# A change to a kernel

A Trainium2 kernel in Tile for eight cores. Each change is traced through the code before it is run; then its result is given, and at the end why.

## The inputs

From the reference program:

~~~python
kernel_name = 'mk_flamingo_gated_d1_seqx_r8_1c1614'
~~~

The reference program's inputs, by name, type and shape, before any split over the cores:

~~~text
x: bfloat16 [64, 128, 128]
ctx_512: bfloat16 [64, 77, 64]
g_xattn: bfloat16 [1]
g_ffn: bfloat16 [1]
L0_xattn_Wq: bfloat16 [128, 128]
L0_xattn_bq: bfloat16 [128]
L0_xattn_Wk: bfloat16 [64, 128]
L0_xattn_bk: bfloat16 [128]
L0_xattn_Wv: bfloat16 [64, 128]
L0_xattn_bv: bfloat16 [128]
L0_xattn_Wo: bfloat16 [128, 128]
L0_xattn_bo: bfloat16 [128]
L0_ffn_Wg: bfloat16 [128, 8]
L0_ffn_bg: bfloat16 [8]
L0_ffn_W1: bfloat16 [8, 128, 512]
L0_ffn_b1: bfloat16 [8, 512]
L0_ffn_W2: bfloat16 [8, 512, 128]
L0_ffn_b2: bfloat16 [8, 128]
~~~

## The kernel

This version passes the check below. Lines that stand in the diff are not repeated here, as marked.

~~~python
import numpy as np
import ml_dtypes
from concourse import mybir
AF = mybir.ActivationFunctionType
# ... lines 5 to 10 stand in the diff
def input_shard_spec():
    ax = ("core_a", "core_b", "hbm")
    return {"x": (ax, None, None), "ctx_512": (ax, None, None)}
def _consts():
    c = np.zeros((128, 196), np.float32)
    c[:, :128] = np.eye(128)
    on = np.zeros((128, 20, 3), np.float32)
    for u in range(20):
        t = u % 5
        for r in range(128):
            row = 128 * t + r
            if row < 8 * KV:
                on[r, u, row // KV - HB[t]] = 1.0
    c[:, 128:188] = on.reshape(128, 60)
    for p in range(128):
        c[p, 188 + (p // 8) % 8] = 1.0
    return c.astype(ml_dtypes.bfloat16)
def _head_rows():
    c = np.zeros((16, 2, 640), np.float32)
    for hf in range(2):
# ... lines 31 to 36 stand in the diff
    ET = mybir.EngineType
    AX = mybir.AxisListType
    out = outs[0]
    x, ctx = ins["x"], ins["ctx_512"]
    from contextlib import ExitStack
    with ExitStack() as es:
        cp = es.enter_context(tc.sbuf_pool(name="cp", bufs=1))
        wp = es.enter_context(tc.sbuf_pool(name="wp", bufs=2))
        big = es.enter_context(tc.psum_pool(name="big", bufs=2))
        yps = es.enter_context(tc.psum_pool(name="yps", bufs=2))
        mps = es.enter_context(tc.psum_pool(name="mps", bufs=2))
        cst = cp.tile([128, 196], BF, name="cst")
        ctab = nc.inline_tensor(_consts(), name="ctab")
        htab = nc.inline_tensor(_head_rows(), name="htab")
        hneg = cp.tile([16, 2, 640], BF, name="hneg")
        xs = [cp.tile([128, 2, 128], BF, name=f"xs{g}") for g in range(4)]
        xv = x[:, :, :].rearrange("(g b) t d -> g (b t) d", g=4)
        cx = cp.tile([KV, 8, 64], BF, name="cx")
        wq = cp.tile([128, 128], BF, name="wq")
        wk = cp.tile([64, 128], BF, name="wk")
        wv = cp.tile([64, 128], BF, name="wv")
        wo = cp.tile([128, 128], BF, name="wo")
        bqk = cp.tile([128, 2], BF, name="bqk")
        bvc = cp.tile([128, 1], BF, name="bvc")
        gts = cp.tile([128, 2], BF, name="gts")
        bor = cp.tile([1, 128], BF, name="bor")
        wg = cp.tile([128, 8], BF, name="wg")
        wgb = cp.tile([128, 8], BF, name="wgb")
        wgp = cp.tile([128, 8], BF, name="wgp")
        b2s = cp.tile([8, 128], BF, name="b2s")
        w1 = cp.tile([128, 8, 512], BF, name="w1")
        w1b = cp.tile([128, 8, 512], BF, name="w1b")
        w1p = cp.tile([128, 8, 512], BF, name="w1p")
        w2 = cp.tile([128, 8, 4, 128], BF, name="w2")
        mK = cp.tile([128, 8, KV], BF, name="mK")
        ident = cst[:, 0:128]
        oV = cst[:, 128:188].rearrange("p (u j) -> p u j", u=20)
        xn = [cp.tile([128, 2, 128], BF, name=f"xn{g}") for g in range(4)]
        x2n = [cp.tile([128, 2, 128], BF, name=f"x2n{g}") for g in range(4)]
        kbd = [cp.tile([128, 2, 640], BF, name=f"kbd{g}") for g in range(4)]
        vbd = [cp.tile([128, 20, 3, 9], BF, name=f"vbd{g}") for g in range(4)]
        nhalf = cp.tile([128, 4], F32, name="nhalf")
        ones = cp.tile([128, 1], F32, name="ones")
        onr = cp.tile([1, 128], BF, name="onr")
        flg = cp.tile([128, 4], F32, name="flg")
        bad = cp.tile([1, 1], mybir.dt.int32, name="bad")
        W1 = ins["L0_ffn_W1"][:, :, :].rearrange("e d f -> d e f")
        W2 = ins["L0_ffn_W2"][:, :, :].rearrange("e (p c) d -> p e c d", c=4)
        def xload(g, eng):
# ... lines 86 to 377 stand in the diff
                    every[g][:], o[g][:].rearrange("p j d -> p (j d)"), remote_sem=cc.sems[0], repeat="R p f -> S p R f"
                )
                cc.wait_inc(cc.sems[0], 16, acquire=[every[g][:]])
# ... lines 381 to 415 stand in the diff
~~~

## The check

Each version is built for the chip and then run in the instruction-level simulator with its race detector on. The run must end, and the outputs must be finite and agree with the reference within bounds. A version can fail by a data race, a semaphore race, a deadlock, NaN or inf, wrong values, a read of memory that it has not written, or a refusal by the build. The simulator fills memory that was never written with NaN and refuses most reads of bytes that still belong to an earlier tile. Tile gives a tile its slot at its first write; tiles of one tag take their slots in the order in which the code first writes them, while other ready work may be reordered; a deadlock over slots is found when the kernel is built.

## Change 1, to the kernel above

~~~diff
--- before.py
+++ after.py
@@ -5,6 +5,7 @@
 AL = mybir.AluOpType
 BF = mybir.dt.bfloat16
 F32 = mybir.dt.float32
+LAT = {"T": 230, "V": 140, "S": 200, "G": 170, "D": 0}
 HB = (0, 1, 3, 4, 5)
 NT = 5
 KV = 77
@@ -31,6 +32,133 @@
         for r in range(8 * KV):
             c[8 * hf + r // KV, hf, r] = -1.0
     return c.astype(ml_dtypes.bfloat16)
+class Lazy:
+    def __init__(self, pool, shape, dtype, name, tag=None, bufs=None):
+        self.args = (pool, shape, dtype, name, tag, bufs)
+        self.tag = tag or name
+        self.bufs = bufs
+        self.t = None
+    def __getitem__(self, k):
+        if self.t is None:
+            pool, shape, dtype, name, tag, bufs = self.args
+            self.t = pool.tile(shape, dtype, name=name, tag=self.tag, bufs=self.bufs)
+        return self.t[k]
+class Plan:
+    def __init__(self, tc, engines):
+        self.tc, self.engines = tc, engines
+        self.free = {k: 0.0 for k in engines}
+        self.done = {}
+        self.ring = {}
+        self.ops = []
+        self.direct = False
+    def op(self, engs, fn, r=(), w=(), pr=0.0):
+        if self.direct:
+            fn(self.engines[engs[0][0]])
+            return
+        self.ops.append(dict(engs=engs, fn=fn, r=list(r), w=list(w), pr=pr, i=len(self.ops)))
+    def build(self):
+        lastw, readers, users = {}, {}, {}
+        for o in self.ops:
+            deps = set()
+            for k in o["r"]:
+                if k in lastw:
+                    deps.add(lastw[k])
+                readers.setdefault(k, []).append(o["i"])
+            for k in o["w"]:
+                if k in lastw:
+                    deps.add(lastw[k])
+                for q in readers.get(k, ()):
+                    if q != o["i"]:
+                        deps.add(q)
+                lastw[k] = o["i"]
+                readers[k] = []
+            deps.discard(o["i"])
+            o["deps"] = deps
+            o["lz"] = []
+            for k in o["r"] + o["w"]:
+                z = k[0] if isinstance(k, tuple) else k
+                if isinstance(z, Lazy):
+                    users.setdefault(z, []).append(o["i"])
+                    if z not in o["lz"]:
+                        o["lz"].append(z)
+        self.users = users
+        tail = [0.0] * len(self.ops)
+        for o in reversed(self.ops):
+            t = tail[o["i"]] + o["engs"][0][1] + LAT[o["engs"][0][0]]
+            tail[o["i"]] = t
+            for d in o["deps"]:
+                tail[d] = max(tail[d], t)
+        for o in self.ops:
+            o["key"] = tail[o["i"]] + o["pr"]
+    def run(self, avail, slack=90.0):
+        self.build()
+        ops, fin, eng_of = self.ops, {}, {}
+        pending = set(range(len(ops)))
+        order = []
+        given = {}
+        def slot_time(z):
+            ring = self.ring.setdefault(z.tag, [])
+            if z in given or len(ring) < z.bufs:
+                return 0.0
+            old = ring[-z.bufs]
+            t = 0.0
+            for u in self.users.get(old, ()):
+                if u not in fin:
+                    return None
+                t = max(t, fin[u] + LAT[eng_of[u]])
+            return t
+        while pending:
+            best = {}
+            for i in pending:
+                o = ops[i]
+                if any(d not in fin for d in o["deps"]):
+                    continue
+                t0, ok = 0.0, True
+                for z in o["lz"]:
+                    s = slot_time(z)
+                    if s is None:
+                        ok = False
+                        break
+                    t0 = max(t0, s)
+                if not ok:
+                    continue
+                for k in o["r"] + o["w"]:
+                    t0 = max(t0, avail.get(k, 0.0))
+                pick = None
+                for e, c in o["engs"]:
+                    st = max(t0, self.free[e])
+                    for d in o["deps"]:
+                        l = LAT[eng_of[d]]
+                        if eng_of[d] == e:
+                            l = 0 if e == "T" else (130 if e == "V" else 60)
+                        st = max(st, fin[d] + l)
+                    if pick is None or st + c < pick[0] + pick[2]:
+                        pick = (st, e, c)
+                best.setdefault(pick[1], []).append((pick[0], -o["key"], i, pick[2]))
+            assert best, "no op can be placed"
+            e = min(best, key=lambda q: min(best[q])[0])
+            s0 = min(best[e])[0]
+            st, _, i, c = min((b for b in best[e] if b[0] <= s0 + slack), key=lambda b: (b[1], b[0]))
+            fin[i] = st + c
+            eng_of[i] = e
+            self.free[e] = st + c
+            for z in ops[i]["lz"]:
+                if z not in given:
+                    given[z] = True
+                    self.ring.setdefault(z.tag, []).append(z)
+            pending.discard(i)
+            order.append((i, e))
+        for i, e in order:
+            ops[i]["fn"](self.engines[e])
+        self.end = dict(self.free)
+        import linecache
+        for i, e in order:
+            c = ops[i]["fn"].__code__
+            print("LOG", e, round(fin[i]), c.co_firstlineno, linecache.getline(c.co_filename, c.co_firstlineno).strip()[:70], "W", [k if not isinstance(k, tuple) else k[1:] if not isinstance(k[0],Lazy) else k[0].args[3] for k in ops[i]["w"] if not isinstance(k,Lazy)])
+        self.ops = []
+        self.ring = {}
+def mm(*ns):
+    return sum(max(27.0, 0.515 * n + 1) for n in ns)
 def kernel(tc, ins, outs):
     nc = tc.nc
     V, S, G, T = nc.vector, nc.scalar, nc.gpsimd, nc.tensor
@@ -86,292 +214,360 @@
             eng.dma_start(out=xs[g][:], in_=xv[g].rearrange("(p j) d -> p j d", j=2))
         def col(dst, n, eng):
             eng.dma_start(out=dst, in_=ins[n][:].unsqueeze(1))
-        A, B = nc.sync, nc.scalar
+        A = nc.sync
         xload(0, A)
-        B.dma_start(out=cst[:], in_=ctab[:, :])
+        A.dma_start(out=cst[:], in_=ctab[:, :])
         A.dma_start(out=cx[:], in_=ctx[:, :, :].rearrange("b k c -> k b c"))
         A.dma_start(out=wk[:], in_=ins["L0_xattn_Wk"][:, :])
-        B.dma_start(out=wq[:], in_=ins["L0_xattn_Wq"][:, :])
+        A.dma_start(out=wq[:], in_=ins["L0_xattn_Wq"][:, :])
+        col(bqk[:, 1:2], "L0_xattn_bk", A)
         col(bqk[:, 0:1], "L0_xattn_bq", A)
-        col(bqk[:, 1:2], "L0_xattn_bk", A)
-        B.dma_start(out=wv[:], in_=ins["L0_xattn_Wv"][:, :])
+        A.dma_start(out=wv[:], in_=ins["L0_xattn_Wv"][:, :])
         xload(1, A)
-        A.dma_start(out=wo[:], in_=ins["L0_xattn_Wo"][:, :])
         A.dma_start(out=gts[:, 0:1], in_=ins["g_xattn"][:].partition_broadcast(128))
         A.dma_start(out=gts[:, 1:2], in_=ins["g_ffn"][:].partition_broadcast(128))
+        A.dma_start(out=wo[:], in_=ins["L0_xattn_Wo"][:, :])
+        col(bvc[:], "L0_xattn_bv", A)
+        A.dma_start(out=bor[:], in_=ins["L0_xattn_bo"][:].unsqueeze(0))
         xload(2, A)
         xload(3, A)
-        col(bvc[:], "L0_xattn_bv", A)
-        A.dma_start(out=bor[:], in_=ins["L0_xattn_bo"][:].unsqueeze(0))
         A.dma_start(out=w1p[127:128, :, :], in_=ins["L0_ffn_b1"][:, :].unsqueeze(0))
-        A.dma_start(out=wgp[127:128, :], in_=ins["L0_ffn_bg"][:].unsqueeze(0))
-        A.dma_start(out=wg[:], in_=ins["L0_ffn_Wg"][:, :])
-        A.dma_start(out=wgb[:], in_=ins["L0_ffn_Wg"][127, :].partition_broadcast(128))
         for e0 in (0, 4):
             es_ = slice(e0, e0 + 4)
             A.dma_start(out=w1[:, es_, :], in_=W1[:, es_, :])
             A.dma_start(out=w1b[:, es_, :], in_=ins["L0_ffn_W1"][es_, 127, :].partition_broadcast(128))
             A.dma_start(out=w2[:, es_, :, :], in_=W2[:, es_, :, :])
+            if e0 == 0:
+                A.dma_start(out=wgp[127:128, :], in_=ins["L0_ffn_bg"][:].unsqueeze(0))
+                A.dma_start(out=wg[:], in_=ins["L0_ffn_Wg"][:, :])
+                A.dma_start(out=wgb[:], in_=ins["L0_ffn_Wg"][127, :].partition_broadcast(128))
         A.dma_start(out=b2s[:], in_=ins["L0_ffn_b2"][:, :])
         A.dma_start(out=hneg[:], in_=htab[:, :, :])
-        V.memset(nhalf[:], -0.5)
-        V.memset(ones[:], 1.0)
-        V.memset(onr[:], 1.0)
+        pl = Plan(tc, {"T": T, "V": V, "S": S, "G": G})
+        op = pl.op
+        def W(shape, dtype, name, bufs=4):
+            return Lazy(wp, shape, dtype, name, bufs=bufs)
+        def M(shape, dtype, name):
+            return Lazy(mps, shape, dtype, name, tag="m", bufs=2)
+        def Y(shape, dtype, name):
+            return Lazy(yps, shape, dtype, name, tag="y", bufs=2)
+        def Big(shape, dtype, name):
+            return Lazy(big, shape, dtype, name, tag="b", bufs=2)
         tg = cp.tile([128, 2], F32, name="tg")
         bqf = cp.tile([128, 2], F32, name="bqf")
         wog = cp.tile([128, 128], BF, name="wog")
         bog = cp.tile([1, 128], BF, name="bog")
-        for g in range(4):
-            G.memset(x2n[g][:, :, 127:128], 1.0)
-            G.memset(kbd[g][:, :, 616:640], 0.0)
-        G.tensor_copy(mK[:], cst[:, 188:196].unsqueeze(2).to_broadcast([128, 8, KV]))
-        for g in range(4):
-            G.tensor_copy(vbd[g][:, :, :, 8], oV)
         ctR = cp.tile([64, 8, 3, KV], BF, name="ctR")
+        qT = [cp.tile([128, 2, 2, 64], BF, name=f"qT{g}") for g in range(4)]
+        x2 = [cp.tile([128, 2, 128], F32, name=f"x2{g}") for g in range(4)]
+        x2T = [cp.tile([128, 2, 128], BF, name=f"x2T{g}") for g in range(4)]
+        wgt = [cp.tile([128, 2, 8], F32, name=f"wgt{g}") for g in range(4)]
+        acc0 = [cp.tile([128, 2, 128], F32, name=f"acc{g}") for g in range(4)]
+        every = [cp.tile([128, 8, 256], BF, name=f"every{g}") for g in range(4)]
+        o = [cp.tile([128, 2, 128], BF, name=f"o{g}") for g in range(4)]
+        ov = out[:, :, :].rearrange("(r g b) t d -> g r (b t) d", r=8, g=4)
+        def BIAS(g):
+            return 9000.0 * (3 - g)
+        def small_consts():
+            op([("V", 20)], lambda e: e.memset(nhalf[:], -0.5), w=["nhalf"], pr=9e4)
+            op([("S", 75)], lambda e: e.activation(tg[:], nhalf[:, 0:2], AF.Tanh), r=["nhalf"], w=["tg"], pr=9e4)
+            op([("V", 20)], lambda e: e.memset(ones[:], 1.0), w=["ones"], pr=9e4)
+            op([("V", 140)], lambda e: e.memset(onr[:], 1.0), w=["onr"], pr=9e4)
+            for g in range(4):
+                op([("G", 40)], lambda e, g=g: e.memset(x2n[g][:, :, 127:128], 1.0), w=[("x2n1", g)], pr=9e4)
+                op([("G", 70)], lambda e, g=g: e.memset(kbd[g][:, :, 616:640], 0.0), w=[("kbdz", g)], pr=9e4)
+            op([("G", 640)], lambda e: e.tensor_copy(mK[:], cst[:, 188:196].unsqueeze(2).to_broadcast([128, 8, KV])),
+               r=["cst"], w=["mK"], pr=9e4)
+            for g in range(4):
+                op([("G", 270)], lambda e, g=g: e.tensor_copy(vbd[g][:, :, :, 8], oV), r=["cst"], w=[("vbd1", g)], pr=BIAS(g))
+            op([("V", 70)], lambda e: e.tensor_copy(bqf[:], bqk[:]), r=["bqk"], w=["bqf"], pr=9e4)
         def context(q):
-            pt = mps.tile([64, 4, 80], BF, tag="m", name="pctx")
-            for i in range(4):
-                T.transpose(pt[:, i, 0:KV], cx[:, 4 * q + i, :], ident[0:KV, 0:KV])
+            pt = M([64, 4, 80], BF, "pctx")
             b = slice(4 * q, 4 * q + 4)
-            V.tensor_copy(ctR[:, b, 0, :], pt[:, :, 0:KV])
-            S.copy(ctR[:, b, 1:3, :], pt[:, :, 0:KV].unsqueeze(2).to_broadcast([64, 4, 2, KV]))
-        def layernorm(src, dst, ncol, eng):
-            st = wp.tile([128, 2, 6], F32, name="st")
-            mv = wp.tile([128, 2, 2], F32, name="mv")
-            ve = wp.tile([128, 2], F32, name="ve")
-            rs = wp.tile([128, 2], F32, name="rs")
-            for j in range(2):
-                V.bn_stats(st[:, j, :], src[:, j, :])
-                V.bn_aggr(mv[:, j, :], st[:, j, :])
-            V.tensor_scalar(ve[:], mv[:, :, 1], 1e-5, None, op0=AL.add)
-            G.tensor_tensor(rs[:], ve[:], nhalf[:, 0:2], AL.pow)
-            for j in range(2):
-                eng.tensor_scalar(
+            pr = BIAS(2 * q)
+            def tr(e):
+                for i in range(4):
+                    e.transpose(pt[:, i, 0:KV], cx[:, 4 * q + i, :], ident[0:KV, 0:KV])
+            op([("T", mm(80, 80, 80, 80))], tr, r=["cx", "cst"], w=[pt], pr=pr)
+            op([("V", 225)], lambda e: e.tensor_copy(ctR[:, b, 0, :], pt[:, :, 0:KV]), r=[pt], w=[("c0", q)], pr=pr)
+            if q == 0:
+                op([("S", 564)], lambda e: e.copy(
+                    ctR[:, b, 1:3, :], pt[:, :, 0:KV].unsqueeze(2).to_broadcast([64, 4, 2, KV])),
+                    r=[pt], w=[("c1", q)], pr=pr)
+            else:
+                for rr in (1, 2):
+                    op([("G", 420)], lambda e, rr=rr: e.tensor_copy(ctR[:, b, rr, :], ctR[:, b, 0, :]),
+                       r=[("c0", q)], w=[("c1", q)], pr=pr)
+        def layernorm(src, ks, dst, kd, ncol, eng, pr):
+            st = W([128, 2, 6], F32, "st")
+            mv = W([128, 2, 2], F32, "mv")
+            ve = W([128, 2], F32, "ve")
+            rs = W([128, 2], F32, "rs")
+            for j in range(2):
+                op([("V", 202)], lambda e, j=j: e.bn_stats(st[:, j, :], src[:, j, :]), r=ks(j), w=[(st, j)], pr=pr)
+            for j in range(2):
+                op([("V", 75)], lambda e, j=j: e.bn_aggr(mv[:, j, :], st[:, j, :]), r=[(st, j)], w=[(mv, j)], pr=pr)
+            op([("V", 70)], lambda e: e.tensor_scalar(ve[:], mv[:, :, 1], 1e-5, None, op0=AL.add),
+               r=[(mv, 0), (mv, 1)], w=[ve], pr=pr)
+            op([("G", 664)], lambda e: e.tensor_tensor(rs[:], ve[:], nhalf[:, 0:2], AL.pow), r=[ve, "nhalf"], w=[rs], pr=pr + 2000)
+            for j in range(2):
+                op(eng, lambda e, j=j: e.tensor_scalar(
                     dst[:, j, 0:ncol], src[:, j, 0:ncol], mv[:, j, 0:1], rs[:, j : j + 1],
-                    op0=AL.subtract, op1=AL.mult,
-                )
-        def transpose_pair(src, dst):
-            pt = mps.tile([128, 2, 128], BF, tag="m", name="ptr")
-            for j in range(2):
-                T.transpose(pt[:, j, :], src[:, j, :], ident)
-            V.tensor_copy(dst, pt[:])
-        qT = {}
+                    op0=AL.subtract, op1=AL.mult), r=ks(j) + [rs, (mv, j)], w=[kd(j)], pr=pr)
         def prep(g):
-            layernorm(xs[g], xn[g], 128, V if g == 0 else G)
-            if g % 2 == 0:
-                context(g // 2)
-            if g == 0:
-                V.tensor_copy(bqf[:], bqk[:])
-            pk = mps.tile([128, 2, KV], F32, tag="m", name="pk")
-            T.matmul(pk[:], wk[:], ctR[:, 2 * g : 2 * g + 2, 0, :], start=True, stop=True)
-            kT = wp.tile([128, 2, KV], BF, name="kT")
-            V.tensor_scalar(kT[:], pk[:], bqf[:, 1:2], None, op0=AL.add)
+            pr = BIAS(g)
+            q = g // 2
+            layernorm(xs[g], lambda j: [f"xs{g}"], xn[g], lambda j: ("xn", g, j), 128, [("V", 223)], pr)
+            pk = M([128, 2, KV], F32, "pk")
+            op([("T", mm(154))], lambda e: e.matmul(pk[:], wk[:], ctR[:, 2 * g : 2 * g + 2, 0, :], start=True, stop=True),
+               r=["wk", ("c0", q)], w=[pk], pr=pr)
+            kT = W([128, 2, KV], BF, "kT")
+            op([("V", 285)], lambda e: e.tensor_scalar(kT[:], pk[:], bqf[:, 1:2], None, op0=AL.add),
+               r=[pk, "bqf"], w=[kT], pr=pr)
             for b in range(2):
-                (V if g < 2 else G).tensor_tensor(
+                op([("V", 390)] if g < 2 else [("G", 1303)], lambda e, b=b: e.tensor_tensor(
                     kbd[g][:, b, 0:616].rearrange("p (h k) -> p h k", h=8),
-                    mK[:], kT[:, b, :].unsqueeze(1).to_broadcast([128, 8, KV]), AL.mult,
-                )
-            xT = wp.tile([128, 2, 128], BF, name="xT")
-            transpose_pair(xn[g], xT[:])
-            pq = mps.tile([128, 2, 2, 64], F32, tag="m", name="pq")
-            T.matmul(pq[:].rearrange("p j b c -> p (j b c)"), wq[:], xT[:].rearrange("p j c -> p (j c)"), start=True, stop=True)
-            qT[g] = cp.tile([128, 2, 2, 64], BF, name=f"qT{g}")
-            S.activation(
-                qT[g][:].rearrange("p b j c -> p j b c"), pq[:], AF.Identity, bias=bqf[:, 0:1]
-            )
-            pv = yps.tile([128, 20, 24], F32, tag="y", name="pv")
-            for b in range(2):
+                    mK[:], kT[:, b, :].unsqueeze(1).to_broadcast([128, 8, KV]), AL.mult),
+                    r=[kT, "mK", ("kbdz", g)], w=[("kbd", g, b)], pr=pr)
+            xT = W([128, 2, 128], BF, "xT")
+            pt = M([128, 2, 128], BF, "ptr")
+            for j in range(2):
+                op([("T", mm(128))], lambda e, j=j: e.transpose(pt[:, j, :], xn[g][:, j, :], ident),
+                   r=["cst", ("xn", g, j)], w=[(pt, j)], pr=pr)
+            op([("V", 198)], lambda e: e.tensor_copy(xT[:], pt[:]), r=[(pt, 0), (pt, 1)], w=[xT], pr=pr)
+            pq = M([128, 2, 2, 64], F32, "pq")
+            op([("T", mm(256))], lambda e: e.matmul(
+                pq[:].rearrange("p j b c -> p (j b c)"), wq[:], xT[:].rearrange("p j c -> p (j c)"), start=True, stop=True),
+                r=["wq", xT], w=[pq], pr=pr)
+            def addq(e):
+                dst = qT[g][:].rearrange("p b j c -> p j b c")
+                if e is S:
+                    e.activation(dst, pq[:], AF.Identity, bias=bqf[:, 0:1])
+                else:
+                    e.tensor_scalar(dst, pq[:], bqf[:, 0:1], None, op0=AL.add)
+            op([("S", 358)] if g < 1 else [("V", 392)], addq, r=[pq, "bqf"], w=[("qT", g)], pr=pr)
+            pv = Y([128, 20, 24], F32, "pv")
+            def vmm(e, b):
                 cr = ctR[:, 2 * g + b, :, :].rearrange("p r k -> p (r k)")
                 for hf in range(2):
                     for t in range(NT):
                         k0 = (128 * t) % KV
                         c0 = (8 * hf + HB[t]) * 8
-                        T.matmul(
+                        e.matmul(
                             pv[:, (b * 2 + hf) * 5 + t, :], cr[:, k0 : k0 + 128], wv[:, c0 : c0 + 24],
                             start=True, stop=True,
                         )
-            V.tensor_tensor(
+            for b in range(2):
+                op([("T", 300)], lambda e, b=b: vmm(e, b), r=["wv", ("c0", q), ("c1", q)], w=[(pv, b)], pr=pr)
+            op([("V", 569)], lambda e: e.tensor_tensor(
                 vbd[g][:, :, :, 0:8], pv[:].rearrange("p u (j d) -> p u j d", j=3),
-                oV.unsqueeze(3).to_broadcast([128, 20, 3, 8]), AL.mult,
-            )
+                oV.unsqueeze(3).to_broadcast([128, 20, 3, 8]), AL.mult),
+                r=["cst", (pv, 0), (pv, 1)], w=[("vbd", g)], pr=pr)
         def late_consts():
-            S.activation(tg[:], gts[:], AF.Tanh)
-            pb = mps.tile([1, 128], F32, tag="m", name="pb")
-            T.matmul(pb[:], bvc[:], wo[:], start=True, stop=True)
-            bo1 = wp.tile([1, 128], F32, name="bo1")
-            V.tensor_tensor(bo1[:], pb[:], bor[:], AL.add)
-            V.tensor_scalar(bog[:], bo1[:], tg[0:1, 0:1], None, op0=AL.mult)
-            V.tensor_scalar(wog[:], wo[:], tg[:, 0:1], None, op0=AL.mult)
-            V.tensor_tensor(wgp[0:127, :], wg[0:127, :], wgb[0:127, :], AL.subtract)
-        def ffn_consts():
-            for e in range(8):
-                (V if e < 3 else G).tensor_tensor(w1p[0:127, e, :], w1[0:127, e, :], w1b[0:127, e, :], AL.subtract)
+            pr = BIAS(0)
+            op([("S", 75)], lambda e: e.activation(tg[:], gts[:], AF.Tanh), r=["gts"], w=["tg"], pr=pr)
+            pb = M([1, 128], F32, "pb")
+            op([("T", 70)], lambda e: e.matmul(pb[:], bvc[:], wo[:], start=True, stop=True), r=["bvc", "wo"], w=[pb], pr=pr)
+            bo1 = W([1, 128], F32, "bo1")
+            op([("V", 202)], lambda e: e.tensor_tensor(bo1[:], pb[:], bor[:], AL.add), r=[pb, "bor"], w=[bo1], pr=pr)
+            op([("V", 196)], lambda e: e.tensor_scalar(bog[:], bo1[:], tg[0:1, 0:1], None, op0=AL.mult), r=[bo1, "tg"], w=["bog"], pr=pr)
+            op([("V", 163)], lambda e: e.tensor_scalar(wog[:], wo[:], tg[:, 0:1], None, op0=AL.mult), r=["wo", "tg"], w=["wog"], pr=pr)
+            op([("V", 73)], lambda e: e.tensor_tensor(wgp[0:127, :], wg[0:127, :], wgb[0:127, :], AL.subtract),
+               r=["wg"], w=["wgp"], pr=pr)
+            for x in range(8):
+                op([("V", 335), ("G", 1105)], lambda e, x=x: e.tensor_tensor(
+                    w1p[0:127, x, :], w1[0:127, x, :], w1b[0:127, x, :], AL.subtract),
+                    r=[("w1", x)], w=[("w1p", x)], pr=-1000 * x)
         UN = ((0, 4), (4, 8), (8, 10))
-        x2 = [cp.tile([128, 2, 128], F32, name=f"x2{g}") for g in range(4)]
-        x2T = [cp.tile([128, 2, 128], BF, name=f"x2T{g}") for g in range(4)]
-        wgt = [cp.tile([128, 2, 8], F32, name=f"wgt{g}") for g in range(4)]
-        acc0 = [cp.tile([128, 2, 128], F32, name=f"acc{g}") for g in range(4)]
-        lastexp = []
         def true_max(g):
             mT = wp.tile([16, 2, 128], BF, name="mT")
             for b in range(2):
-                mm = wp.tile([128, 16], BF, name="mm")
+                mx = wp.tile([128, 16], BF, name="mm")
                 for hf in range(2):
                     sl = slice(64 * hf, 64 * hf + 64)
-                    pm = big.tile([128, 2, 512], F32, tag="b", name="pm")
+                    pm = big.tile([128, 2, 512], F32, tag="b", bufs=2, name="pm")
                     for q in range(2):
                         T.matmul(
                             pm[:, q, 0:308], qT[g][sl, b, :, :].rearrange("p j c -> p (j c)"),
                             kbd[g][sl, b, 308 * q : 308 * q + 308], start=True, stop=True,
                         )
                     V.tensor_reduce(
-                        mm[:, 8 * hf : 8 * hf + 8].rearrange("p (q h) -> p q h", q=2),
+                        mx[:, 8 * hf : 8 * hf + 8].rearrange("p (q h) -> p q h", q=2),
                         pm[:, :, 0:308].rearrange("p q (h k) -> p q h k", h=4), AX.X, AL.max,
                     )
-                pt = mps.tile([16, 128], BF, tag="m", name="pmt")
-                T.transpose(pt[:], mm[:], ident)
+                pt = mps.tile([16, 128], BF, tag="m", bufs=2, name="pmt")
+                T.transpose(pt[:], mx[:], ident)
                 V.tensor_copy(mT[:, b, :], pt[:])
             return mT
         def attn(g, safe):
+            pr = BIAS(g)
             mT = true_max(g) if safe else None
             P = []
-            for lo, hi in UN:
+            for u, (lo, hi) in enumerate(UN):
                 n = hi - lo
-                ps = big.tile([128, 2, 4, 128], F32, tag="b", name="ps")
-                for i in range(n):
-                    b, t = divmod(lo + i, 5)
-                    for hf in range(2):
-                        sl = slice(64 * hf, 64 * hf + 64)
-                        T.matmul(
-                            ps[:, hf, i, :], kbd[g][sl, b, 128 * t : 128 * t + 128],
-                            qT[g][sl, b, :, :].rearrange("p j c -> p (j c)"), start=True, stop=not safe,
-                        )
-                        if safe:
-                            T.matmul(
-                                ps[:, hf, i, :], hneg[:, hf, 128 * t : 128 * t + 128], mT[:, b, :],
-                                start=False, stop=True,
+                ps = Big([128, 2, 4, 128], F32, "ps")
+                def scores(e, lo=lo, n=n, ps=ps):
+                    for i in range(n):
+                        b, t = divmod(lo + i, 5)
+                        for hf in range(2):
+                            sl = slice(64 * hf, 64 * hf + 64)
+                            e.matmul(
+                                ps[:, hf, i, :], kbd[g][sl, b, 128 * t : 128 * t + 128],
+                                qT[g][sl, b, :, :].rearrange("p j c -> p (j c)"), start=True, stop=not safe,
                             )
-                pe = wp.tile([128, 2, 4, 128], BF, name="pe", bufs=5)
-                ex = S.activation(pe[:, :, 0:n, :], ps[:, :, 0:n, :], AF.Exp, scale=float(1 / np.sqrt(8.0)))
+                            if safe:
+                                e.matmul(
+                                    ps[:, hf, i, :], hneg[:, hf, 128 * t : 128 * t + 128], mT[:, b, :],
+                                    start=False, stop=True,
+                                )
+                bs = sorted({(lo + i) // 5 for i in range(n)})
+                op([("T", n * 80)], scores, r=[("qT", g)] + [("kbd", g, b) for b in bs], w=[ps, "scores"], pr=pr)
+                pe = W([128, 2, 4, 128], BF, "pe", bufs=6)
+                op([("S", 50 + 0.833 * 256 * n)], lambda e, n=n, ps=ps, pe=pe: e.activation(
+                    pe[:, :, 0:n, :], ps[:, :, 0:n, :], AF.Exp, scale=float(1 / np.sqrt(8.0))),
+                    r=[ps], w=[pe, "table"], pr=pr)
                 P.append(pe)
-            if not safe:
-                lastexp.append(ex)
-            po = yps.tile([128, 2, 16, 9], F32, tag="y", name="po")
-            for b in range(2):
+            po = Y([128, 2, 16, 9], F32, "po")
+            def av(e, b):
                 k = 0
                 for t in range(NT):
                     for hf in range(2):
                         u = b * 5 + t
                         h0 = 8 * hf + HB[t]
-                        T.matmul(
+                        e.matmul(
                             po[:, b, h0 : h0 + 3, :], P[u // 4][:, hf, u % 4, :],
                             vbd[g][:, (b * 2 + hf) * 5 + t, :, :], start=(k == 0), stop=(k == 9),
                             skip_group_check=True,
                         )
                         k += 1
-            zr = wp.tile([128, 2, 16], F32, name="zr")
-            V.reciprocal(zr[:], po[:, :, :, 8])
-            A = wp.tile([128, 2, 16, 8], BF, name="A")
-            V.tensor_tensor(
-                A[:], po[:, :, :, 0:8], zr[:].unsqueeze(3).to_broadcast([128, 2, 16, 8]), AL.mult
-            )
+            for b in range(2):
+                op([("T", 310)], lambda e, b=b: av(e, b), r=[P[b], P[b + 1], ("vbd", g), ("vbd1", g)], w=[(po, b)], pr=pr)
+            zr = W([128, 2, 16], F32, "zr")
+            op([("V", 265)], lambda e: e.reciprocal(zr[:], po[:, :, :, 8]), r=[(po, 0), (po, 1)], w=[zr], pr=pr)
+            A = W([128, 2, 16, 8], BF, "A")
+            op([("V", 335)], lambda e: e.tensor_tensor(
+                A[:], po[:, :, :, 0:8], zr[:].unsqueeze(3).to_broadcast([128, 2, 16, 8]), AL.mult),
+                r=[(po, 0), (po, 1), zr], w=[A], pr=pr)
             if not safe:
-                zc = wp.tile([128, 2, 16], F32, name="zc")
-                zb = wp.tile([128, 2, 16], F32, name="zb")
-                V.tensor_scalar(zc[:], po[:, :, :, 8], 1e-30, 1e30, op0=AL.max, op1=AL.min)
-                V.scalar_tensor_tensor(
-                    zb[:], zc[:], 1.0, po[:, :, :, 8], op0=AL.mult, op1=AL.not_equal,
-                    accum_out=flg[:, g : g + 1],
-                )
-            pt = mps.tile([128, 2, 2, 64], BF, tag="m", name="pat")
-            for b in range(2):
-                T.transpose(pt[:, b, :, :].rearrange("p j c -> p (j c)"), A[:, b, :, :].rearrange("p h d -> p (h d)"), ident)
-            AT = wp.tile([128, 2, 2, 64], BF, name="AT")
-            V.tensor_copy(AT[:], pt[:].rearrange("p b j c -> p j b c"))
-            pw = mps.tile([128, 2, 128], F32, tag="m", name="pw")
-            for j in range(2):
-                T.matmul(pw[:, j, :], AT[:, j, :, :].rearrange("p b c -> p (b c)"), wog[:], start=True, stop=False)
-                T.matmul(pw[:, j, :], onr[:], bog[:], start=False, stop=True)
-            V.tensor_tensor(x2[g][:], pw[:], xs[g][:], AL.add)
-            layernorm(x2[g], x2n[g], 127, V)
-            transpose_pair(x2n[g], x2T[g][:])
+                zc = W([128, 2, 16], F32, "zc")
+                zb = W([128, 2, 16], F32, "zb")
+                op([("V", 98)], lambda e: e.tensor_scalar(zc[:], po[:, :, :, 8], 1e-30, 1e30, op0=AL.max, op1=AL.min),
+                   r=[(po, 0), (po, 1)], w=[zc], pr=pr)
+                op([("V", 102)], lambda e: e.scalar_tensor_tensor(
+                    zb[:], zc[:], 1.0, po[:, :, :, 8], op0=AL.mult, op1=AL.not_equal, accum_out=flg[:, g : g + 1]),
+                    r=[(po, 0), (po, 1), zc], w=[zb, ("flg", g)], pr=pr)
+            pt = M([128, 2, 2, 64], BF, "pat")
+            def at(e):
+                for b in range(2):
+                    e.transpose(pt[:, b, :, :].rearrange("p j c -> p (j c)"), A[:, b, :, :].rearrange("p h d -> p (h d)"), ident)
+            op([("T", mm(128, 128))], at, r=[A], w=[pt], pr=pr)
+            AT = W([128, 2, 2, 64], BF, "AT")
+            op([("V", 198)], lambda e: e.tensor_copy(AT[:], pt[:].rearrange("p b j c -> p j b c")), r=[pt], w=[AT], pr=pr)
+            pw = M([128, 2, 128], F32, "pw")
+            def proj(e):
+                for j in range(2):
+                    e.matmul(pw[:, j, :], AT[:, j, :, :].rearrange("p b c -> p (b c)"), wog[:], start=True, stop=False)
+                    e.matmul(pw[:, j, :], onr[:], bog[:], start=False, stop=True)
+            op([("T", mm(128, 128, 128, 128))], proj, r=[AT, "wog", "bog", "onr"], w=[pw], pr=pr)
+            op([("V", 335)], lambda e: e.tensor_tensor(x2[g][:], pw[:], xs[g][:], AL.add), r=[pw, f"xs{g}"], w=[("x2", g)], pr=pr)
+            layernorm(x2[g], lambda j: [("x2", g)], x2n[g], lambda j: ("x2n", g, j), 127, [("V", 256)], pr)
+            pt2 = M([128, 2, 128], BF, "ptr2")
+            for j in range(2):
+                op([("T", mm(128))], lambda e, j=j: e.transpose(pt2[:, j, :], x2n[g][:, j, :], ident),
+                   r=["cst", ("x2n", g, j), ("x2n1", g)], w=[(pt2, j)], pr=pr)
+            op([("V", 198)], lambda e: e.tensor_copy(x2T[g][:], pt2[:]), r=[(pt2, 0), (pt2, 1)], w=[("x2T", g)], pr=pr)
         def gate(g):
-            pl = mps.tile([128, 2, 8], F32, tag="m", name="pl")
-            for j in range(2):
-                T.matmul(pl[:, j, :], x2T[g][:, j, :], wgp[:], start=True, stop=True)
-            mx = wp.tile([128, 2, 8], F32, name="mx")
-            dl = wp.tile([128, 2, 8], F32, name="dl")
-            th = wp.tile([128, 2, 8], F32, name="th")
-            dn = wp.tile([128, 2, 8], F32, name="dn")
-            E = wp.tile([128, 2, 8], F32, name="E")
-            EM = wp.tile([128, 2, 8], F32, name="EM")
-            sm = wp.tile([128, 2], F32, name="sm")
-            s2 = wp.tile([128, 2], F32, name="s2")
-            den = wp.tile([128, 2], F32, name="den")
-            for j in range(2):
-                V.max(mx[:, j, :], pl[:, j, :])
-            V.tensor_tensor(dl[:], pl[:], mx[:, :, 0:1].to_broadcast([128, 2, 8]), AL.subtract)
-            S.activation(th[:], dl[:], AF.Tanh, scale=0.5)
-            G.tensor_scalar(dn[:], th[:], -1.0, 1.0, op0=AL.mult, op1=AL.add)
-            V.reciprocal(dn[:], dn[:])
-            for j in range(2):
-                V.scalar_tensor_tensor(
+            pr = BIAS(g) - 4000
+            plg = M([128, 2, 8], F32, "plg")
+            def lg(e):
+                for j in range(2):
+                    e.matmul(plg[:, j, :], x2T[g][:, j, :], wgp[:], start=True, stop=True)
+            op([("T", 60)], lg, r=[("x2T", g), "wgp"], w=[plg], pr=pr)
+            mx = W([128, 2, 8], F32, "mx")
+            lo = W([128, 2, 8], F32, "lo")
+            dl = W([128, 2, 8], F32, "dl")
+            th = W([128, 2, 8], F32, "th")
+            dn = W([128, 2, 8], F32, "dn")
+            E = W([128, 2, 8], F32, "E")
+            EM = W([128, 2, 8], F32, "EM")
+            sm = W([128, 2], F32, "sm")
+            s2 = W([128, 2], F32, "s2")
+            den = W([128, 2], F32, "den")
+            op([("V", 75)], lambda e: e.tensor_copy(lo[:], plg[:]), r=[plg], w=[lo], pr=pr)
+            for j in range(2):
+                op([("V", 73)], lambda e, j=j: e.max(mx[:, j, :], lo[:, j, :]), r=[lo], w=[(mx, j)], pr=pr)
+            op([("V", 85)], lambda e: e.tensor_tensor(dl[:], lo[:], mx[:, :, 0:1].to_broadcast([128, 2, 8]), AL.subtract),
+               r=[lo, (mx, 0), (mx, 1)], w=[dl], pr=pr)
+            op([("S", 80)], lambda e: e.activation(th[:], dl[:], AF.Tanh, scale=0.5), r=[dl], w=[th], pr=pr)
+            op([("V", 75)], lambda e: e.tensor_scalar(dn[:], th[:], -1.0, 1.0, op0=AL.mult, op1=AL.add), r=[th], w=[dn], pr=pr)
+            op([("V", 170)], lambda e: e.reciprocal(dn[:], dn[:]), r=[dn], w=[dn], pr=pr)
+            for j in range(2):
+                op([("V", 85)], lambda e, j=j: e.scalar_tensor_tensor(
                     E[:, j, :], th[:, j, :], 1.0, dn[:, j, :], op0=AL.add, op1=AL.mult,
-                    accum_out=sm[:, j : j + 1],
-                )
-                V.scalar_tensor_tensor(
-                    EM[:, j, :], pl[:, j, :], mx[:, j, 1:2], E[:, j, :], op0=AL.is_ge, op1=AL.mult,
-                    accum_out=s2[:, j : j + 1],
-                )
-            V.scalar_tensor_tensor(den[:], sm[:], 1e-8, s2[:], op0=AL.mult, op1=AL.add)
-            V.reciprocal(den[:], den[:])
-            V.tensor_scalar(den[:], den[:], tg[:, 1:2], None, op0=AL.mult)
-            V.tensor_tensor(wgt[g][:], EM[:], den[:].unsqueeze(2).to_broadcast([128, 2, 8]), AL.mult)
-            wb = wp.tile([128, 2, 8], BF, name="wb")
-            G.tensor_copy(wb[:], wgt[g][:])
-            pwt = mps.tile([8, 2, 128], BF, tag="m", name="pwt")
-            for j in range(2):
-                T.transpose(pwt[:, j, :], wb[:, j, :], ident)
-            wT = wp.tile([8, 2, 128], BF, name="wT")
-            V.tensor_copy(wT[:], pwt[:])
-            pb2 = mps.tile([128, 2, 128], F32, tag="m", name="pb2")
-            for j in range(2):
-                T.matmul(pb2[:, j, :], wT[:, j, :], b2s[:], start=True, stop=True)
-            V.tensor_tensor(acc0[g][:], pb2[:], x2[g][:], AL.add)
-        every = [cp.tile([128, 8, 256], BF, name=f"every{g}") for g in range(4)]
-        o = [cp.tile([128, 2, 128], BF, name=f"o{g}") for g in range(4)]
-        ov = out[:, :, :].rearrange("(r g b) t d -> g r (b t) d", r=8, g=4)
+                    accum_out=sm[:, j : j + 1]), r=[th, dn], w=[(E, j), (sm, j)], pr=pr)
+            for j in range(2):
+                op([("V", 135)], lambda e, j=j: e.scalar_tensor_tensor(
+                    EM[:, j, :], lo[:, j, :], mx[:, j, 1:2], E[:, j, :], op0=AL.is_ge, op1=AL.mult,
+                    accum_out=s2[:, j : j + 1]), r=[lo, (mx, j), (E, j)], w=[(EM, j), (s2, j)], pr=pr)
+            op([("V", 71)], lambda e: e.scalar_tensor_tensor(den[:], sm[:], 1e-8, s2[:], op0=AL.mult, op1=AL.add),
+               r=[(sm, 0), (sm, 1), (s2, 0), (s2, 1)], w=[den], pr=pr)
+            op([("V", 81)], lambda e: e.reciprocal(den[:], den[:]), r=[den], w=[den], pr=pr)
+            op([("V", 130)], lambda e: e.tensor_scalar(den[:], den[:], tg[:, 1:2], None, op0=AL.mult), r=[den, "tg"], w=[den], pr=pr)
+            op([("V", 85)], lambda e: e.tensor_tensor(wgt[g][:], EM[:], den[:].unsqueeze(2).to_broadcast([128, 2, 8]), AL.mult),
+               r=[(EM, 0), (EM, 1), den], w=[("wgt", g)], pr=pr)
+            wb = W([128, 2, 8], BF, "wb")
+            op([("V", 77)], lambda e: e.tensor_copy(wb[:], wgt[g][:]), r=[("wgt", g)], w=[wb], pr=pr)
+            pwt = M([8, 2, 128], BF, "pwt")
+            def wtr(e):
+                for j in range(2):
+                    e.transpose(pwt[:, j, :], wb[:, j, :], ident)
+            op([("T", mm(128, 128))], wtr, r=[wb], w=[pwt], pr=pr)
+            wT = W([8, 2, 128], BF, "wT")
+            op([("V", 198)], lambda e: e.tensor_copy(wT[:], pwt[:]), r=[pwt], w=[wT], pr=pr)
+            pb2 = M([128, 2, 128], F32, "pb2")
+            def bb(e):
+                for j in range(2):
+                    e.matmul(pb2[:, j, :], wT[:, j, :], b2s[:], start=True, stop=True)
+            op([("T", mm(128, 128))], bb, r=[wT, "b2s"], w=[pb2], pr=pr)
+            op([("V", 335)], lambda e: e.tensor_tensor(acc0[g][:], pb2[:], x2[g][:], AL.add),
+               r=[pb2, ("x2", g)], w=[("acc", g, 0), ("acc", g, 1)], pr=pr)
         def ffn(g):
+            pr = BIAS(g) - 6000
             acc = acc0[g]
-            H, Y = {}, {}
-            def up(e):
-                ph = big.tile([128, 4, 256], F32, tag="b", name="ph")
-                for c in range(4):
-                    T.matmul(
-                        ph[:, c, :], w1p[:, e, c::4], x2T[g][:].rearrange("p j c -> p (j c)"),
-                        start=True, stop=True,
-                    )
-                H[e] = wp.tile([128, 4, 256], BF, name="h", bufs=3)
-                S.activation(H[e][:], ph[:], AF.Gelu_apprx_tanh)
-            def down(e):
-                if e % 2 == 0:
-                    Y[0] = yps.tile([128, 2, 2, 128], F32, tag="y", name="py")
-                py, ei = Y[0], e % 2
-                for j in range(2):
+            H, YY = {}, {}
+            def up(x):
+                ph = Big([128, 4, 256], F32, "ph")
+                def u(e):
                     for c in range(4):
-                        T.matmul(
-                            py[:, ei, j, :], H[e][:, c, 128 * j : 128 * j + 128], w2[:, e, c, :],
+                        e.matmul(
+                            ph[:, c, :], w1p[:, x, c::4], x2T[g][:].rearrange("p j c -> p (j c)"),
+                            start=True, stop=True,
+                        )
+                op([("T", mm(256, 256, 256, 256))], u, r=[("x2T", g), ("w1p", x), "b1", "scores"], w=[ph], pr=pr)
+                h = H[x] = W([128, 4, 256], BF, "h", bufs=4)
+                op([("S", 904)], lambda e: e.activation(h[:], ph[:], AF.Gelu_apprx_tanh), r=[ph, "table"], w=[h], pr=pr)
+            def down(x):
+                if x % 2 == 0:
+                    YY[0] = Y([128, 2, 2, 128], F32, "py")
+                py, ei, h = YY[0], x % 2, H[x]
+                def d(e, j):
+                    for c in range(4):
+                        e.matmul(
+                            py[:, ei, j, :], h[:, c, 128 * j : 128 * j + 128], w2[:, x, c, :],
                             start=(c == 0), stop=(c == 3),
                         )
-                    V.scalar_tensor_tensor(
-                        (o[g] if e == 7 else acc)[:, j, :], py[:, ei, j, :], wgt[g][:, j, e : e + 1], acc[:, j, :],
-                        op0=AL.mult, op1=AL.add,
-                    )
+                for j in range(2):
+                    op([("T", mm(128, 128, 128, 128))], lambda e, j=j: d(e, j), r=[h, ("w2", x)], w=[(py, ei, j)], pr=pr)
+                for j in range(2):
+                    dst, kd = (o[g], ("o", g, j)) if x == 7 else (acc, ("acc", g, j))
+                    op([("V", 263)], lambda e, j=j, dst=dst: e.scalar_tensor_tensor(
+                        dst[:, j, :], py[:, ei, j, :], wgt[g][:, j, x : x + 1], acc[:, j, :],
+                        op0=AL.mult, op1=AL.add), r=[(py, ei, j), ("wgt", g), ("acc", g, j)], w=[kd], pr=pr)
             up(0)
-            for e in range(8):
-                if e < 7:
-                    up(e + 1)
-                down(e)
+            for x in range(8):
+                if x < 7:
+                    up(x + 1)
+                down(x)
         def send(g):
             with tc.collective(replica_groups=[list(range(8))], shared_outs=[every[g][:]], sems=1) as cc:
                 cc.remote_dma_broadcast_einops(
@@ -381,35 +577,51 @@
             nc.sync.dma_start(
                 out=ov[g].rearrange("r (p j) d -> p r (j d)", j=2), in_=every[g][:]
             )
+        avail = {"xs0": 2100, "cst": 2450, "cx": 2900, "wk": 3200, "wq": 3500, "bqk": 4250, "wv": 4600, "xs1": 4950,
+                 "gts": 5600, "wo": 6000, "bvc": 6350, "bor": 6700, "xs2": 7100, "xs3": 7500, "b1": 7800,
+                 "wg": 13500, "b2s": 18000}
+        for x in range(8):
+            avail[("w1", x)] = 11500 if x < 4 else 17000
+            avail[("w2", x)] = 13500 if x < 4 else 19000
+        engs = (ET.PE, ET.Activation, ET.DVE, ET.Pool)
+        small_consts()
+        context(0)
         prep(0)
         prep(1)
         late_consts()
-        ffn_consts()
         attn(0, False)
+        attn(1, False)
+        context(1)
         prep(2)
-        attn(1, False)
         prep(3)
         attn(2, False)
         attn(3, False)
         for g in range(4):
             gate(g)
-        with tc.issue_after(lastexp[-1].ins):
-            ffn(0)
-            ffn(1)
-        pf = mps.tile([1, 4], F32, tag="m", name="pf")
+        ffn(0)
+        ffn(1)
+        with tc.manual_schedule(engines=set(engs)):
+            pl.run(avail)
+        print("PLAN1", pl.end)
+        pf = mps.tile([1, 4], F32, tag="m", bufs=2, name="pf")
         T.matmul(pf[:], ones[:], flg[:], start=True, stop=True)
         V.tensor_reduce(bad[:], pf[:], AX.X, AL.max)
-        engs = (ET.PE, ET.Activation, ET.DVE, ET.Pool)
         rv = nc.values_load(bad[:], engines=engs, min_val=0, max_val=128 * 32)
+        pl.direct = True
         with tc.If(rv > 0):
             for g in range(4):
                 attn(g, True)
                 gate(g)
             ffn(0)
             ffn(1)
+        pl.direct = False
         send(0)
         send(1)
-        ffn(2)
-        send(2)
-        ffn(3)
-        send(3)
+        with tc.manual_schedule(engines=set(engs)):
+            ffn(2)
+            pl.run({})
+            send(2)
+            ffn(3)
+            pl.run({})
+            send(3)
+        print("PLAN2", pl.end)
~~~

### Trace

1. Hunks in order.
 - `LAT` added.
 - `Lazy`, `Plan` and `mm` added: deferred tiles and a build-time list scheduler.
 - All loads move to `A = nc.sync`, with `B` gone.
 - The compute body becomes `op(...)` records with read and write keys. Tags are "m", "y", "b" (2 slots each), W tags (4 slots), "pe" 6 and "h" 4.
 - Some work changes engine: `ctR` copies to G, gate arithmetic to V, `addq` to V for g≥1.
 - The tail runs the plan under `tc.manual_schedule`, direct mode in the If, then a second schedule holding `ffn(2)`, `send(2)`, `ffn(3)`, `send(3)`.

2. `Lazy`. `__getitem__` calls `pool.tile` on the first index. In a plan that is inside `ops[i]["fn"](...)`, in placement order. The ring is appended in that same order (`self.ring.setdefault(z.tag, []).append(z)`). So planned slot order and code write order agree. No op introduces two new Lazy objects of one tag.

3. Is each planned order a legal one? An op is skipped while `any(d not in fin for d in o["deps"])`, so every declared RAW, WAR and WAW edge points backwards in the emitted order. The remaining risk is an undeclared true dependency, where a read could be emitted before its write.

4. Key audit of the reads.
 - `scores` reads qT (`("qT", g)`) and kbd (`("kbd", g, b)`, which itself reads `("kbdz", g)` for columns 616:640). Units (0,4), (4,8), (8,10) give b sets {0}, {0,1}, {1}, as `bs` computes.
 - `av` for b=0 touches u 0..4, so P[0] and P[1]. For b=1, u 5..9 uses P[1] and P[2]. `r=[P[b], P[b+1], ("vbd", g), ("vbd1", g)]` covers both, including the ones column.
 - `pk` needs `("c0", q)`, and `vmm` needs c0 and c1. For q=1 both G copies write `("c1", 1)`, and the reader depends on the second, which depends on the first by WAW.
 - The x2n transpose names `("x2n1", g)`; `proj` names wog, bog, onr; the gate logits name wgp; `den` names tg.
 - `ph` names `("w1p", x)`. Row 127 comes from a DMA traced before any op.
 - `at`, `wtr` and the true-max transpose omit cst, but its load is issued earlier in the code, so the tracked RAW edge exists without the key.

5. `tg` is written twice: first from `nhalf[:, 0:2]` as a table warm-up, later from `gts`. Could bog read the warm-up value? Both list `w=["tg"]`, so the second follows the first, and bog, wog and den are recorded later with "tg" in `r`. `lastw["tg"]` is then the second Tanh. The real value is read.

6. Late binding of Python closures. The `scores` defaults are `lo=lo, n=n, ps=ps`; the exp lambda binds `n, ps, pe`; j loops bind `j=j`; the w1p loop binds `x=x`. `up` and `down` are calls, so `ph`, `h`, `py` and `ei` are fresh for each. In `down`, `dst=dst` is bound. In `attn`, `pt` is assigned once, with `pt2` a separate name. `A` is local to `attn` there, and the gate tile is `plg`, so `pl` stays the Plan. `mm` is no longer shadowed in `true_max` (`mx`, name "mm").

7. PSUM flags. `po`: `av(0)` is one atomic op with start at k=0, which clears the bank bits. The other nine matmuls overwrite or add by column. `av(1)` then clears bits again, but b=0 is finished by then, or follows wholly afterwards. The Trainium skill's PSUM page says `first_mm` clears bits and not data, so the finished half survives. `py`: each `d(e, j)` is a closed c=0..3 group inside one op, and no other group opens between its matmuls. The split transposes accumulate nothing. V reads of one half beside T writes of the other lie in one tile, so the bank tracker orders them.

8. PSUM space: b 2×4096 bytes is 4 banks, y 2 banks (largest 2048 bytes), m 2 banks; 8 of 8, as before. SBUF grows by W slots from 2 to 4, pe by 2048 bytes, h by 2048, and small tiles. The large cp tiles (four weights at 8192, `every` 16384, kbd 10240) leave the total far below 208 KiB.

9. Slot deadlock in the first plan.
 - All `scores` ops write "scores", a chain g0→g1→g2→g3, and all exps write "table". Hence pe slots are taken in order P0,P1,P2 per group; six slots hold two whole groups.
 - po of the older group becomes ready first, and pv drains into vbd alone.
 - `ph` reads "scores", so FFN tiles cannot take "b" slots ahead of an attention unit.
 - Tag "m": a tile is drained by a V or S op needing xT, AT or wT, each with 4 slots and exactly 4 users in the run. No hold-and-wait.

10. FFN pairs: py(g0, 0-1) waits for h1 of g0. Could g1 fill four h slots first? Both groups share the w1p ops, and `BIAS(0)` exceeds `BIAS(1)` by 9000, so the g0 ups win within slack. A stuck plan would raise `"no op can be placed"` at build. The exact timing is not computable by hand, but the bias points away from it.

11. Operand legality of moved work. G handles `ctR`, kbd for g≥2, mK and w1p: all SBUF, no PSUM. V `addq` takes PSUM plus an fp32 [128,1] scalar. `lo` copies logits to SBUF, so `dl` and `EM` have no PSUM input. `A`, `x2` and `zb` have one PSUM tensor input each. `dn` on V is all SBUF.

12. Direct mode: `fn(self.engines[engs[0][0]])` executes in recorded order; the gate and FFN order is a valid program order. `gate` rewrites acc0, x2 and wgt before the FFN repeats, so the accumulated acc is reset. hneg is used only there, its DMA long issued. Explicit `bufs=2` on true_max tiles matches the Lazy ones.

13. Second schedule: `self.ops` and `self.ring` are cleared, keys have no prior writer, and Tile's own tracking orders x2T, wgt and acc. `o[2]` is fully written for j=0,1 at x=7 before `send(2)` is traced. All cores emit the same collective order, so no core waits on a differently ordered peer. How `manual_schedule` treats a collective inside it is not printed.

14. The log line handles Lazy, tuple and string keys, and every `fn` is a function with `__code__`. It prints and changes nothing.

15. Weighing: no missing key, slot cycle or illegal operand was found. Riskiest new access is `av` reading vbd and P after reordering, closed by `r=[P[b], P[b+1], ("vbd", g), ("vbd1", g)]`. The residual doubts are collectives within manual scheduling and a build-time slot stall. The forecast is a pass.

Verdict before the run: it passes the check (chance of passing: 77 in 100).

### Result

The version passed the check.

## Why change 1 passed

A near version read memory that it had not written, or went out of bounds:

~~~text
concourse.bass_interp.WorkerFailure: Worker process crashed during simulation: 1 (exit code 1), 2 (exit code 1), 3 (exit code 1), 4 (exit code 1), 5 (exit code 1), 6 (exit code 1), 7 (exit code 1), 8 (exit code 1)
Worker 1 raised RuntimeError: Attempt to read data for sbuf tensor wog_184 (id: 53) accessed memory that's uninitialized
(The other workers' errors are in this exception's `raised`, and on stderr.)
~~~

From that version to this one:

~~~diff
--- before.py
+++ after.py
@@ -152,5 +152,8 @@
             ops[i]["fn"](self.engines[e])
         self.end = dict(self.free)
-        self.log = [(round(fin[i] ), e, i) for i, e in order]
+        import linecache
+        for i, e in order:
+            c = ops[i]["fn"].__code__
+            print("LOG", e, round(fin[i]), c.co_firstlineno, linecache.getline(c.co_filename, c.co_firstlineno).strip()[:70], "W", [k if not isinstance(k, tuple) else k[1:] if not isinstance(k[0],Lazy) else k[0].args[3] for k in ops[i]["w"] if not isinstance(k,Lazy)])
         self.ops = []
         self.ring = {}
@@ -586,4 +589,5 @@
         prep(0)
         prep(1)
+        late_consts()
         attn(0, False)
         attn(1, False)
@@ -591,5 +595,4 @@
         prep(2)
         prep(3)
-        late_consts()
         attn(2, False)
         attn(3, False)
~~~

`build` makes dependencies only from ops already recorded: `if k in lastw:` finds a writer, and a later writer gets edges from every reader recorded since the previous write. Listing "wog" in `r` therefore protects `proj` only if the writer was recorded first. This rule is in the code.

Here `late_consts()` stands after `prep(1)` and before `attn(0, False)`, so the writers of `wog`, `bog` and the final `tg` enter `lastw` before the first `proj`. The other inputs follow the same pattern: `context(0)` precedes `prep(0)`, and `context(1)` precedes `prep(2)`.

In the near version `late_consts()` came after `prep(3)`. `proj` of groups 0 and 1 then found no writer, and the `wog` write had to wait for both readers (`for q in readers.get(k, ())`). The reads were thus certain to be emitted before the write, under any timing. The message fits: `sbuf tensor wog_184` `accessed memory that's uninitialized`. It names the tensor but not the reader; `proj` of group 0 or 1 is the one, as its matmul is the only use of `wog` as an input and groups 2 and 3 were recorded after the writer. Moving the call is the only schedule-related difference; the other hunk prints a log.

On a chip. No chip run of this version is shown, and a pass in the simulator leaves that open.

The trace in hindsight. The forecast was right, but the key risk was only half closed. Step 4 says "`proj` names wog, bog, onr" and stops at the key; what decides is that `late_consts()` is recorded before `attn(0, False)`. Step 3 looks only for "an undeclared true dependency"; a declared read recorded before its writer fails too, as the near version shows. Step 5 states the order for `tg`, `bog` and `wog` but does not point to the call that gives it.

Step 12 is false in "`gate` rewrites acc0, x2 and wgt": `gate` writes `acc0` and `wgt`, while `x2` is written in `attn`. Step 9's list for tag "m", "xT, AT or wT", is too short: `pk`, `plg` and `pb` drain into `kT`, `lo` and `bo1`, and other tiles drain into persistent tiles; `kT`, `lo` and `bo1` also have 4 slots and at most 4 users, so its conclusion stands. The PSUM count of 8 banks and the byte figures of step 8 hold.

Steps 10 and 13 rested on timing or unseen builder behaviour; the run settles the stall and the collective for the checker.

To carry over. When a hand-written scheduler derives edges from recorded reads and writes, check that each writer is recorded before its first reader, since a correct key list with a late writer forces the read ahead of the write.
